# A change to a kernel

A Trainium2 kernel in raw Bass. Each change is traced through the code before it is run; then its result is given, and at the end why.

## The inputs

From the reference program:

~~~python
kernel_name = 'mk_gnn_preln_d4_gnn_r8_c51b7b'
~~~

The reference program's inputs, by name, type and shape:

~~~text
x: float32 [12500, 64]
src: int32 [400000]
dst: int32 [400000]
edge_attr_16: float32 [400000, 16]
edge_attr_64: float32 [400000, 64]
L0_gnn_W_l: float32 [64, 64]
L0_gnn_b_l: float32 [64]
L0_gnn_W_r: float32 [64, 64]
L0_gnn_b_r: float32 [64]
L0_gnn_W_e: float32 [16, 64]
L0_gnn_att: float32 [4, 16]
L0_gnn_bias: float32 [64]
L0_gnn_gamma: float32 [64]
L0_gnn_beta: float32 [64]
L1_gnn_W1: float32 [128, 64]
L1_gnn_b1: float32 [64]
L1_gnn_W2: float32 [64, 64]
L1_gnn_b2: float32 [64]
L2_gnn_W_att1: float32 [144, 144]
L2_gnn_b_att1: float32 [144]
L2_gnn_W_att2: float32 [1, 144]
L2_gnn_b_att2: float32 [1]
L2_gnn_W_lin: float32 [64, 64]
L2_gnn_b_lin: float32 [64]
L2_gnn_W_ih: float32 [192, 64]
L2_gnn_b_ih: float32 [192]
L2_gnn_W_hh: float32 [192, 64]
L2_gnn_b_hh: float32 [192]
L3_gnn_W1: float32 [64, 128]
L3_gnn_b1: float32 [128]
L3_gnn_ln_g: float32 [128]
L3_gnn_ln_b: float32 [128]
L3_gnn_W2: float32 [128, 64]
L3_gnn_b2: float32 [64]
L3_gnn_eps: float32 [1]
~~~

## The kernel

This version passes the check below. Parts that the changes do not touch are left out, as marked.

~~~python
from contextlib import ExitStack, contextmanager
import numpy as np
import concourse.bass as bass
from concourse import mybir
F32 = mybir.dt.float32
BF16 = mybir.dt.bfloat16
I32 = mybir.dt.int32
I16 = mybir.dt.int16
ALU = mybir.AluOpType
ACT = mybir.ActivationFunctionType
AX = mybir.AxisListType
P = 128
D = 64
DE = 16
T = 4
GE = T * P
SLOTS = 4
ATT = 2 * D + DE
REC = 82
# ... lines 20 to 27 left out
HEADS = 4
def at_least(eng, sem, value):
    if not isinstance(value, int) or value > 0:
        eng.wait_ge(sem, value)
def steps(eng, n, body, unroll=SLOTS, end=0, fill=None, filled=0):
    rounds = n // unroll
    assert n % unroll == 0 and rounds > 1 + end
    def one(r, with_fill):
        for k in range(unroll):
            body(r * unroll + k, k, r)
            if with_fill:
                fill(k, r)
    one(0, fill is not None and filled > 0)
    loop_fill = min(filled, rounds - end) if fill is not None else 1
    if loop_fill > 1:
        with eng.Fori(1, loop_fill) as r:
            one(r, True)
    if loop_fill < rounds - end:
        with eng.Fori(loop_fill, rounds - end) as r:
            one(r, False)
    for r in range(rounds - end, rounds):
        one(r, fill is not None and r < filled)
def before(g, k, r, by=1):
    return (g - by, (k - by) % SLOTS, r if k >= by else r - 1)
def after(g, k, r, unroll=SLOTS):
    return (g + 1, (k + 1) % unroll, r if k < unroll - 1 else r + 1)
def stage(f, lag, n, g, k, r, unroll=SLOTS):
    if not isinstance(g, int) or 0 <= g - lag < n:
        f(g - lag, (k - lag) % unroll, r + (k - lag) // unroll)
def pipeline(eng, n, body, late, unroll=SLOTS, fill=None, filled=0):
    steps(eng, n, body, unroll, end=1, fill=fill, filled=filled)
    for g in range(n, n + late):
        body(g, g % unroll, g // unroll)
# ... lines 61 to 82 left out
def bcast(ap, axis, n):
# ... lines 84 to 86 left out
    return a.broadcast_to(shape)
# ... lines 88 to 90 left out
    ROWS[_name] = slice(ROWS["_end"] if ROWS else 0, (ROWS["_end"] if ROWS else 0) + _n)
    ROWS["_end"] = ROWS[_name].stop
def program(nc, x, src, dst, ea16, ea64, rowvec, wtab0, w_e, wtab1, w2, wtab2, watt_e, wgru, bgru, w1, w3, out):
    N, E = x.shape[0], src.shape[0]
    NBLK = -(-N // P)
    NB = NBLK + NBLK % 2
# ... lines 97 to 102 stand in the diff
        def dram(name, shape, dt=F32):
            return nc.dram_tensor(name, shape, dt).ap()
        def sb_in(ctx, name, shape, dt=F32):
            return ctx.enter_context(nc.sbuf_tensor(name, shape, dt))
        def ps_in(ctx, name, shape, dt=F32):
            return ctx.enter_context(nc.psum_tensor(name, shape, dt))
        held = []
        def sem_in(ctx, name):
            held.append(nc.alloc_semaphore(name))
            return held[-1]
# ... lines 113 to 121 left out
        keyp = dram("keyp", (1 + E + PAD,), I32)
        srcp = dram("srcp", (E + PAD,), I32)
        key16 = dram("key16", (E + PAD,), I16)
        lastp = dram("lastp", (E + PAD,), I32)
        startp = dram("startp", (E + PAD,))
        eap = dram("eap", (E + PAD, DE))
        rec = dram("rec", (NG * GE, REC), I32)
        tab0 = dram("tab0", (NB * P, D))
        tab1 = dram("tab1", (NB * P, D))
# ... lines 131 to 136 stand in the diff
        identb = sb("identb", [P, P], BF16)
        iota_b = sb("iota_b", [P, P], BF16)
        pcol = sb("pcol", [P, 1])
        X = sb("X", [P, NB, D])
        H = sb("H", [P, NB, D])
        blk = sb("blk", [P, 2, NG], I32)
        base_node = sb("base_node", [P, 1, NG])
        goff = sb("goff", [P, NG], I32)
# ... lines 145 to 149 left out
        def lent(at, n, dt):
            per = 1 if dt is F32 or dt is I32 else 2
            return raw[:, 2 * at:2 * at + 2 * n // per].bitcast(dt)
        posf = lent((PTW - KEPT) // 2, EPP, F32)
# ... lines 154 to 164 left out
        with phase() as ctx:
# ... lines 166 to 170 left out
            s_id, s_x, s_fill, s_dma, s_ones, s_cast = (sem_in(ctx, n) for n in (
# ... lines 172 to 174 left out
            def _(pool):
                pool.memset(ident[:], 0.0).then_inc(s_id, 1)
                pool.wait_ge(s_id, 1)
                pool.affine_select(out=ident[:], in_=ident[:], compare_op=ALU.not_equal, fill=1.0, base=0,
                                   pattern=[[-1, P]], channel_multiplier=1).then_inc(s_id, 1)
                pool.iota(ii[:], [[1, P]], base=0, channel_multiplier=0).then_inc(s_id, 1)
                pool.iota(pi[:], [[0, 1]], base=0, channel_multiplier=1).then_inc(s_id, 1)
            @block.vector
            def _(dve):
# ... lines 184 to 188 left out
                dve.memset(ones[:], 1.0).then_inc(s_ones, 1)
# ... lines 190 to 193 left out
                dve.tensor_copy(identb[:], ident[:]).then_inc(s_cast, 1)
            @block.sync
            def _(sp):
                sp.dma_start(rows[:], rowvec.partition_broadcast(P)).then_inc(s_dma, 16)
                sp.wait_ge(s_x, 1)
                sp.dma_start(X[:, 0:NBLK - 1, :], x[0:P * (NBLK - 1), :].rearrange("(b p) d -> p b d", p=P)).then_inc(s_dma, 16)
                sp.dma_start(X[0:last_rows, NBLK - 1, :], x[P * (NBLK - 1):N, :]).then_inc(s_dma, 16)
                sp.dma_start(keyp[1:1 + E].rearrange("(a b) -> a b", a=16), dst.rearrange("(a b) -> a b", a=16)).then_inc(s_dma, 16)
                sp.dma_start(srcp[0:E].rearrange("(a b) -> a b", a=16), src.rearrange("(a b) -> a b", a=16)).then_inc(s_dma, 16)
                sp.wait_ge(s_fill, 4)
                sp.dma_start(keyp[1 + E:1 + E + PAD].rearrange("(p c) -> p c", p=P), fk[:, 0:8]).then_inc(s_dma, 16)
                sp.dma_start(keyp[0:1].rearrange("(p c) -> p c", p=1), fk[0:1, 0:1]).then_inc(s_dma, 16)
                sp.dma_start(srcp[E:E + PAD].rearrange("(p c) -> p c", p=P), fk[:, 8:16]).then_inc(s_dma, 16)
                sp.dma_start(eap[E:E + PAD, :].rearrange("(p c) d -> p (c d)", p=P), z16[:]).then_inc(s_dma, 16)
                sp.dma_start(lastp[E:E + PAD].rearrange("(p c) -> p c", p=P), fk[:, 0:8]).then_inc(s_dma, 16)
                sp.dma_start(startp[E:E + PAD].rearrange("(p c) -> p c", p=P), fk[:, 8:16].bitcast(F32)).then_inc(s_dma, 16)
                sp.dma_start(key16[E:E + PAD].rearrange("(p c) -> p c", p=P), fk16[:]).then_inc(s_dma, 16)
                sp.wait_ge(s_dma, 16 * 12)
        with phase() as ctx:
# ... lines 213 to 228 left out
            prevk = posf.bitcast(I32)
            nextk = raw[:, PTW - 2 * EPP:PTW].bitcast(I32)
# ... lines 231 to 238 left out
            digit = sb_in(ctx, "digit", [P, 1], I32)
            shift = sb_in(ctx, "shift", [P, 2])
            bound = sb_in(ctx, "bound", [P, 4])
            chunk = sb_in(ctx, "chunk", [P, 1], I32)
            firstk = sb_in(ctx, "firstk", [P, 1])
            begin = sb_in(ctx, "begin", [P, NR])
            small = [sb_in(ctx, f"small{o}", [P, 6, P]) for o in range(2)]
# ... lines 246 to 255 stand in the diff
            ps_f = ps_in(ctx, "ps_f", [P, 512])
            s_k, s_nb, s_gi, s_sel, s_pre, s_dv, s_rows, s_kk = (sem_in(ctx, n) for n in (
                "keys_landed", "neighbours_landed", "group_iota", "selectors", "prepared", "derived", "derived_stored", "keys_kept"))
            s_fr, s_chunk, s_piece, s_lb, s_ct = (sem_in(ctx, n) for n in (
                "first_keys_spread", "chunk_found", "chunk_gathered", "bounds_found", "counts_spread"))
            s_m1, s_sum, s_tot, s_sm, s_past, s_psg, s_tab = (sem_in(ctx, n) for n in (
                "block_mask", "column_sums", "prefix_sums", "table_steps", "past_ready", "group_sums", "group_sums_read"))
# ... lines 263 to 268 stand in the diff
            s_rz, s_rm, s_rec = (sem_in(ctx, n) for n in ("record_zeroed", "record_marked", "records_set"))
            n_rec = -(-NG * T // RUN)
            with nc.Block() as block:
                @block.sync
                def _(sp):
                    sp.dma_start(keys[0], dst.rearrange("(p c) -> p c", p=P)).then_inc(s_k, 16)
                    sp.dma_start(keys[1], src.rearrange("(p c) -> p c", p=P)).then_inc(s_k, 16)
                    sp.dma_start(prevk, keyp[0:E].rearrange("(p c) -> p c", p=P)).then_inc(s_nb, 16)
                    sp.dma_start(nextk, keyp[2:2 + E].rearrange("(p c) -> p c", p=P)).then_inc(s_nb, 16)
                    sp.wait_ge(s_dv, 5)
                    sp.dma_start(lastp[0:E].rearrange("(p c) -> p c", p=P), nextk).then_inc(s_rows, 16)
                    sp.dma_start(startp[0:E].rearrange("(p c) -> p c", p=P), posf).then_inc(s_rows, 16)
                    sp.dma_start(key16[0:E].rearrange("(p c) -> p c", p=P), key16s).then_inc(s_rows, 16)
                    sp.wait_ge(s_rows, 48)
                    sp.dma_start(eap[0:E, :].rearrange("(a b) d -> a (b d)", a=64), ea16.rearrange("(a b) d -> a (b d)", a=64)).then_inc(s_eap, 16)
                    sp.wait_ge(s_rm, 1)
                    places = rec.rearrange("(p r) c -> p r c", p=P)
# ... lines 286 to 296 stand in the diff
                        pool.wait_ge(s_sel, n)
                    pool.memset(sel_f[:], 0.0).then_inc(s_sel, 1)
                    pool.memset(own[:], 0.0).then_inc(s_sel, 1)
                    pool.memset(pick[:], 0.0).then_inc(s_sel, 1)
                    pool.memset(sub_f[:], -1.0).then_inc(s_sel, 1)
                    pool.wait_ge(s_sel, 4)
                    top_row = 3 * (BR - 1)
                    for d in range(3):
                        chosen(sel_f, BR, 3, -top_row - d, float(256 ** d), 5 + 2 * d)
                        chosen(own, BR, 3, -top_row - d, 1.0, 6 + 2 * d)
                    chosen(pick, BR, 3, -top_row, 1.0, 11)
                    pool.affine_select(out=sub_f[:], in_=sub_f[:], compare_op=ALU.is_ge, fill=0.0, base=0,
                                       pattern=[[-1, P]], channel_multiplier=1).then_inc(s_sel, 1)
# ... lines 310 to 318 left out
                def _(dve):
                    def chain_on(sem):
                        n = 0
                        def do(ins):
                            nonlocal n
                            n += 1
                            ins.then_inc(sem, 1)
                            dve.wait_ge(sem, n)
# ... lines 327 to 335 left out
                    dve.scalar_tensor_tensor(nextk, nextk.bitcast(F32), float(FAR), keys[0], ALU.mult, ALU.add).then_inc(s_dv, 1)
# ... lines 337 to 347 left out
                    dve.wait_ge(s_gi, 1)
# ... lines 349 to 360 left out
                    for i in range(NR):
# ... lines 362 to 366 left out
                        dve.tensor_tensor_scan(below[i][0:K3], ps_all[0:K3, 0:EPP], mask[0:K3, 0], 0.0, ALU.add, ALU.bypass).then_inc(s_tot, 1)
# ... lines 368 to 371 left out
                    dve.scalar_tensor_tensor(bound[:, 3:4], bound[:, 1:2], float(EPP), bound[:, 3:4], ALU.mult, ALU.add).then_inc(s_lb, 1)
                    dve.wait_ge(s_ct, 1)
                    for o in range(2):
                        c, gf, gend, pad, padsum, at = (small[o][:, k, :] for k in range(6))
                        if o == 0:
                            do(dve.tensor_copy(gf, ps_c[:, 0, :]))
                            do(dve.memset(c, 0.0))
                            do(dve.tensor_tensor(c[:, 0:P - 1], gf[:, 1:P], gf[:, 0:P - 1], ALU.subtract))
                        else:
                            do(dve.memset(c, 0.0))
                            do(dve.tensor_copy(c[:, 0:NBLK], ps_c[:, 1, 0:NBLK]))
                        do(dve.tensor_scalar(gf, c, float(GE - 1), None, ALU.add))
                        do(dve.tensor_copy(gi[:, o, :], gf))
                        do(dve.tensor_scalar(gi[:, o, :], gi[:, o, :], 9, None, ALU.arith_shift_right))
                        do(dve.tensor_copy(gf, gi[:, o, :]))
                        do(dve.tensor_tensor_scan(gend, gf, gf, 0.0, ALU.add, ALU.bypass))
                        do(dve.scalar_tensor_tensor(pad, gf, float(GE), c, ALU.mult, ALU.subtract))
                        do(dve.tensor_tensor(at, gend, gf, ALU.subtract))
# ... lines 390 to 396 stand in the diff
                        for c in range(NSL):
                            a, b = 512 * c, min(NG, 512 * c + 512)
                            nt += 1
                            dve.wait_ge(s_psg, nt)
                            at_least(dve, s_tab, nt - 1)
                            do(dve.tensor_scalar(fo[:, a:b], ps_g[:, nt % 2, 0:b - a], float(NB), None, ALU.min))
                            if o == 0:
                                do(dve.tensor_scalar(base_node[:, 0, a:b], fo[:, a:b], float(P), None, ALU.mult))
                            dve.tensor_copy(blk[:, o, a:b], fo[:, a:b]).then_inc(s_tab, 1)
                    dve.wait_ge(s_tab, 2 * NSL)
                    for c in range(NSL):
                        a, b = 512 * c, min(NG, 512 * c + 512)
                        nt += 1
                        dve.wait_ge(s_psg, nt)
# ... lines 411 to 417 stand in the diff
                                                    begin[0:K3, i:i + 1]))
                        whole = below[i].bitcast(I32)
                        do(dve.tensor_scalar(whole[0:K3], below[i][0:K3], begin[0:K3, i:i + 1], None, ALU.add))
                        do(dve.tensor_tensor(whole[0:K3], whole[0:K3], digit[0:K3, 0:1].broadcast_to([K3, EPP]), ALU.arith_shift_right))
                        do(dve.tensor_scalar(whole[0:K3], whole[0:K3], 255, None, ALU.bitwise_and))
# ... lines 423 to 425 left out
                    for i in range(NR):
# ... lines 427 to 431 left out
                        def kept(j, u):
                            b = j + BR * i
                            for h, cs in enumerate(halves):
# ... lines 435 to 437 left out
                                dve.copy_predicated(posf[:, x:y], mask[:, u, x:y].bitcast(I16), ps_all[:, x:y]).then_inc(s_place, 1)
# ... lines 439 to 445 left out
                def _(pe):
                    pe.wait_ge(s_pre, 1)
                    pe.matmul(ps_f[:, 0:P], firstk[:].broadcast_to([P, P]), ident[:], start=True, stop=True).then_inc(s_fr, 1)
                    for i in range(NR):
                        def column_sums(j, u):
# ... lines 451 to 453 left out
                            for a, b in chunks:
                                mm = pe.matmul(ps_all[0:K3, a:b], band[:, bass.ds(j * 3, K3)], mask[:, u, a:b],
                                               start=isinstance(j, int) and j == 0, stop=isinstance(j, int) and j == per[i] - 1)
                            mm.then_inc(s_sum, 1)
                        by_two(pe, per[i], column_sums)
                    pe.wait_ge(s_tot, NR)
                    for i in range(NR):
                        pe.matmul(ps_c[:, 1, BR * i:BR * i + per[i]], below[i][0:K3, EPP - 1:EPP].broadcast_to([K3, P]), pick[0:K3, 0:per[i]],
                                  start=True, stop=True)
                    pe.wait_ge(s_lb, 1)
                    pe.matmul(ps_c[:, 0, :], bound[:, 3:4].broadcast_to([P, P]), ident[:], start=True, stop=True).then_inc(s_ct, 1)
                    pe.wait_ge(s_past, 1)
                    nt = 0
                    for o, w in ((0, None), (1, None), (0, 1)):
                        for c in range(NSL):
                            a, b = 512 * c, min(NG, 512 * c + 512)
                            nt += 1
                            at_least(pe, s_tab, nt - 2)
# ... lines 472 to 477 stand in the diff
                            b = j + BR * i
                            pe.wait_ge(s_m2, b + 1)
                            for h, cs in enumerate(halves):
                                at_least(pe, s_place, b * len(halves) - (len(halves) - 1 - h))
                                for x, y in cs:
                                    pe.matmul(ps_all[:, x:y], sub[:], mask[:, u, x:y], start=True, stop=False)
                                    mm = pe.matmul(ps_all[:, x:y], sel[0:K3, bass.ds(j, 1)].broadcast_to([K3, P]), dig[i][0:K3, x:y], start=False, stop=True)
                                mm.then_inc(s_rank[h], 1)
                        by_two(pe, per[i], places)
        ACC = sb("ACC", [P, NB + 1, HEADS * (D // HEADS + 1)])
        def in_place_of_h(ctx, *buffers):
            views, used = [], 0
            lent = SLOTS * T * sum(width for _, width in buffers) <= NB * D
            for name, width in buffers:
                size = SLOTS * T * width
                views.append(H[:].rearrange("p b d -> p (b d)")[:, used:used + size].rearrange("p (k t c) -> p k t c", k=SLOTS, t=T)
                             if lent else sb_in(ctx, name, [P, SLOTS, T, width]))
# ... lines 495 to 498 left out
            def do(ins):
                nonlocal n
                n += 1
                ins.then_inc(sem, 1)
                eng.wait_ge(sem, n)
            return do
        def layer_input(layer):
            with phase() as ctx:
                st = sb_in(ctx, f"ln_stat{layer}", [P, 4, NB])
                epsc = sb_in(ctx, f"ln_eps{layer}", [P, 1])
                s_v, s_var, s_std = (sem_in(ctx, f"{n}{layer}") for n in ("ln_steps", "ln_var_ready", "ln_std_ready"))
# ... lines 510 to 530 left out
        def node_tables(layer, weights, width, n_gather, table, fold=False):
            n_pt = width - n_gather
            PT = PT2 if layer == 2 else PT1
            with phase() as ctx:
# ... lines 535 to 539 left out
                ps_t = ps_in(ctx, f"ps_t{layer}", [P, 2, 512])
                ps_w = ps_in(ctx, f"ps_w{layer}", [P, 2, 512])
                s_w, s_one, s_fold, s_hb, s_t, s_hT, s_mm, s_st, s_p0, s_r, s_p1, s_pt = (sem_in(ctx, f"{n}{layer}") for n in (
                    "weights_landed", "ones_row", "weights_folded", "block_copied", "block_turned", "turned_copied", "rows_ready", "rows_staged",
                    "first_part", "first_rest", "second_part", "rows_kept"))
                s_out = [sem_in(ctx, f"rows_stored{layer}_{k}") for k in range(2)]
                with nc.Block() as block:
# ... lines 547 to 557 left out
                    def _(dve):
                        dve.memset(hT[D:D + 1, :, :], 1.0).then_inc(s_one, 1)
                        if fold:
                            dve.wait_ge(s_w, 16)
                            dve.tensor_tensor(w[0:D, D:2 * D], w[0:D, D:2 * D], w[0:D, 0:D], ALU.subtract).then_inc(s_fold, 1)
# ... lines 563 to 565 left out
                        def keep(b, k, r):
                            dve.wait_ge(s_st, b + 1)
                            part = [PT[:, bass.ds(b, 1), i, 0:n_pt].rearrange("p a d -> p (a d)") for i in range(3)]
                            settle(dve)
                            dve.tensor_copy(part[0], ps_w[:, k, n_gather:width]).then_inc(s_p0, 1)
                            dve.wait_ge(s_p0, b + 1)
                            at_least(dve, s_pt, b)
                            dve.tensor_tensor(rest[:], ps_w[:, k, n_gather:width], part[0], ALU.subtract).then_inc(s_r, 1)
                            dve.wait_ge(s_r, b + 1)
                            settle(dve)
                            dve.tensor_copy(part[1], rest[:]).then_inc(s_p1, 1)
                            dve.wait_ge(s_p1, b + 1)
                            dve.tensor_tensor(part[2], rest[:], part[1], ALU.subtract).then_inc(s_pt, 1)
                        one_ahead(dve, NB, (copy, -1), (keep, 0))
                    @block.tensor
                    def _(pe):
# ... lines 582 to 584 left out
                        def body(b, k, r):
# ... lines 586 to 588 left out
                            pe.transpose(ps_t[0:D, k, 0:P], hb[:, k, :], ident[:]).then_inc(s_t, 1)
# ... lines 590 to 604 left out
        def attention(layer, order, table, heads, width, we, n_val):
            R = table.shape[1]
            PT = PT2 if layer == 2 else PT1
            VC = n_val // heads + 1
# ... lines 609 to 612 left out
            with phase() as ctx:
# ... lines 614 to 623 left out
                else:
                    rs = sbl("rs", [P, SLOTS, T, REC], I32)
# ... lines 626 to 629 left out
                if layer == 0:
                    G, oh, Gv = in_place_of_h(ctx, (f"G{layer}", R), (f"oh{layer}", P), (f"Gv{layer}", R))
                else:
                    G, oh = in_place_of_h(ctx, (f"G{layer}", R), (f"oh{layer}", P))
# ... lines 634 to 654 left out
                V = sbl("V", [P, T, heads, VC])
# ... lines 656 to 663 left out
                ps_a = ps_in(ctx, f"ps_a{layer}", [P, 512])
                zv = [ps_z[:, b, 0:tpb * width].rearrange("p (t c) -> p t c", t=tpb) for b in range(banks)]
                s_w, s_mi, s_eac = seml("ea_weights"), seml("maxima_set"), seml("ea_together")
                s_ld = [seml(f"edges_landed{k}_") for k in range(SLOTS)]
# ... lines 668 to 679 left out
                with nc.Block() as block:
# ... lines 681 to 725 left out
                    def _(dve):
# ... lines 727 to 735 left out
                        def onehot(g, k, r):
# ... lines 737 to 817 left out
                        def keep(g, k, r):
                            acc = ACC[:, bass.ds(blocks[0], 1), 0:heads * VC].rearrange("p a (h c) -> p (a h) c", h=heads)
                            dve.wait_ge(s_corr, g + 1)
                            at_least(dve, s_done, g)
                            dve.tensor_tensor(acc, acc, bcast(corr[:, k % 2], 2, VC), ALU.mult).then_inc(s_sc, 1)
                            dve.wait_ge(s_sc, g + 1)
                            dve.wait_ge(s_acc, g + 1)
                            dve.tensor_tensor(acc, acc, ps_a[:, 0:heads * VC].rearrange("p (h c) -> p h c", h=heads), ALU.add).then_inc(s_done, 1)
# ... lines 826 to 852 left out
                    def _(pe):
                        pe.wait_ge(s_w, 16 * T)
                        pe.wait_ge(s_sel, 1)
                        def turn(g, k, r):
# ... lines 857 to 859 left out
                            for t in range(T):
                                mm = pe.transpose(ps_oh[:, t, :], ohb[:, q, t, :], identb[:])
# ... lines 862 to 868 left out
                            mm = pe.transpose(ps_ea[0:T * DE, 0:P], ea[:, k], ident[:])
                            mm.then_inc(s_eaP, 1)
                        def turn_scores(g, k, r):
                            pe.wait_ge(s_lp, g + 1)
                            at_least(pe, s_lTc, g)
                            for t in range(T):
                                mm = pe.transpose(ps_lT[0:2 * heads, t * P:(t + 1) * P], lgp[:, t].rearrange("p a h -> p (a h)"), identb[:])
# ... lines 876 to 890 left out
                        def key_rows(g, k, r):
                            blk_g = pe.value_load(blk[0:1, order, bass.ds(g, 1)], min_val=0, max_val=NB)
                            pe.wait_ge(s_ohN, g + 1)
                            for t in range(T):
                                for i in range(3):
                                    mm = pe.matmul(zv[t // tpb][:, t % tpb, :], ohN[:, k, t, :], PT[:, bass.ds(blk_g, 1), i, 0:width].rearrange("p a c -> p (a c)"),
                                                   start=False, stop=(i == 2 and t % tpb == tpb - 1))
                            mm.then_inc(s_z, 1)
                        def edge_maxima(g, k, r):
# ... lines 900 to 902 left out
                            for t in range(T):
                                for i in range(2):
                                    mm = pe.matmul(ps_m[:, t * heads:(t + 1) * heads], ohN[:, k, t, :], mnp[:, i], start=(i == 0), stop=(i == 1))
# ... lines 906 to 993 left out
        def source_attention():
            U = AHEAD
            R, width, v0 = ATT + D, ATT, ATT
            VC = D + 1
            PT = PT2
            att = rows[:, ROWS["w_att2"]]
            tpb = T // 2
            with phase() as ctx:
# ... lines 1002 to 1045 left out
                with nc.Block() as block:
# ... lines 1047 to 1085 left out
                    def _(dve):
# ... lines 1087 to 1135 left out
                        def keep(g, k, r, b):
                            acc = ACC[:, bass.ds(b, 1), 0:VC].rearrange("p a c -> p (a c)")
                            dve.wait_ge(s_corr, g + 1)
                            dve.wait_ge(s_acc, g + 1)
                            at_least(dve, s_done, g)
                            settle(dve)
                            dve.scalar_tensor_tensor(acc, acc, corr[:, k % SLOTS:k % SLOTS + 1], ps_a[:, k % 2, 0:VC], ALU.mult, ALU.add).then_inc(s_done, 1)
# ... lines 1143 to 1161 left out
                    def _(pe):
# ... lines 1163 to 1174 left out
                        def key_rows(g, k, r):
                            blk_g = pe.value_load(blk[0:1, 1, bass.ds(g, 1)], min_val=0, max_val=NB)
                            pe.wait_ge(s_ohN, g + 1)
                            for t in range(T):
                                for i in range(3):
                                    mm = pe.matmul(zv[t // tpb][:, t % tpb, :], ohN[:, k % SLOTS].rearrange("n (p t) -> n t p", t=T)[:, t, :],
# ... lines 1181 to 1183 left out
                        def spread(g, k, r):
                            pe.wait_ge(s_hi, g + 1)
                            at_least(pe, s_mn, g)
                            for t in range(T):
                                mm = pe.matmul(lbv[:, t, :], hi[:, t:t + 1].broadcast_to([P, P]), identb[:], start=True, stop=True)
                            mm.then_inc(s_lb, 1)
                        def edge_maxima(g, k, r):
                            pe.wait_ge(s_mn, g + 1)
                            at_least(pe, s_d0, g)
                            for t in range(T):
                                mm = pe.matmul(ps_m[:, t:t + 1], ohN[:, k % SLOTS].rearrange("n (p t) -> n t p", t=T)[:, t, :], mn[:],
                                               start=True, stop=True)
                            mm.then_inc(s_me, 1)
                        def node_sums(g, k, r):
                            pe.wait_ge(s_oh, g + 1)
                            at_least(pe, s_done, g - 1)
                            for t in range(T):
                                mm = pe.matmul(ps_a[:, k % 2, 0:VC], oh[:, k % SLOTS, t, :], G[:, k % SLOTS, t, v0:R + 1],
# ... lines 1202 to 1223 left out
                    def _(act):
# ... lines 1225 to 1232 left out
                        def features(g, k, r):
# ... lines 1234 to 1327 left out
        def segment_max():
            with phase() as ctx:
# ... lines 1330 to 1338 left out
                zr = sb_in(ctx, "m_zr", [P, T, D])
                zT = sb_in(ctx, "m_zT", [D, GE])
                S = sb_in(ctx, "m_S", [D, 2, GE])
                Sx = sb_in(ctx, "m_Sx", [P, T, D + 1])
                ps_z = ps_in(ctx, "m_ps_z", [P, T, P])
                ps_t = ps_in(ctx, "m_ps_t", [P, GE])
                ps_m = ps_in(ctx, "m_ps_m", [P, GE])
                ps_s = ps_in(ctx, "m_ps_s", [P, T, P])
                ps_a = ps_in(ctx, "m_ps_a", [P, 512])
# ... lines 1348 to 1351 left out
                s_ld = [sem_in(ctx, f"m_edges_landed{k}") for k in range(SLOTS)]
# ... lines 1353 to 1355 left out
                PT = PT1
                filler = scatter_fill(ctx, 1, 2 * ROUNDS, (1,), (3,), (1,), NSTEP - 2 * ROUNDS)
                with nc.Block() as block:
# ... lines 1359 to 1392 left out
                    def _(dve):
                        dve.memset(Sx[:], 1.0).then_inc(s_one, 1)
                        def onehots(g, k, r):
                            dve.wait_ge(s_ld[k], (r + 1) * (16 * N_LOADS))
                            at_least(dve, s_kr, g - 1)
                            settle(dve)
                            dve.tensor_scalar(ohN[:, k % 2], row[:, k], base_node[:, 0, bass.ds(g, 1)], pcol[:],
                                              ALU.subtract, ALU.is_equal).then_inc(s_ohN, 1)
                        def last_edges(g, k, r):
                            at_least(dve, s_ohL, g)
                            dve.tensor_scalar(lol[:], last[:, k], base_node[:, 0, bass.ds(g, 1)], None, ALU.subtract).then_inc(s_lol, 1)
# ... lines 1404 to 1417 left out
                        def add(g, k, r):
# ... lines 1419 to 1421 left out
                            dve.tensor_tensor(z[:], ps_z[:, :, 0:D], G[:, k], ALU.add).then_inc(s_z, 1)
                        def keep(g, k, r):
                            blk_g = dve.value_load(blk[0:1, 0, bass.ds(g, 1)], min_val=0, max_val=NB)
                            acc = ACC[:, bass.ds(blk_g, 1), 0:D + 1].rearrange("p a c -> p (a c)")
                            dve.wait_ge(s_acc, g + 1)
                            at_least(dve, s_done, g)
                            dve.tensor_tensor(acc, acc, ps_a[:, 0:D + 1], ALU.add).then_inc(s_done, 1)
# ... lines 1429 to 1438 left out
                    def _(pe):
                        pe.wait_ge(s_w, 16)
                        def turn_hidden(g, k, r):
                            pe.wait_ge(s_zr, g + 1)
                            at_least(pe, s_zT, g)
                            settle(pe)
                            for t in range(T):
                                mm = pe.transpose(ps_t[0:D, :].rearrange("d (p t) -> d t p", t=T)[:, t, :], zr[:, t, :], ident[:])
                            mm.then_inc(s_tp, 1)
                        def messages(g, k, r):
# ... lines 1449 to 1452 left out
                        def key_rows(g, k, r):
                            blk_g = pe.value_load(blk[0:1, 0, bass.ds(g, 1)], min_val=0, max_val=NB)
                            pe.wait_ge(s_ohN, g + 1)
                            at_least(pe, s_z, g)
                            for t in range(T):
                                for i in range(3):
                                    mm = pe.matmul(ps_z[:, t, 0:D], ohN[:, k % 2].rearrange("n (p t) -> n t p", t=T)[:, t, :], PT[:, bass.ds(blk_g, 1), i, 0:D].rearrange("p a c -> p (a c)"),
                                                   start=(i == 0), stop=(i == 2))
                            mm.then_inc(s_kr, 1)
                        def turn_scanned(g, k, r):
# ... lines 1463 to 1466 left out
                            for t in range(T):
                                mm = pe.transpose(ps_s[:, t, 0:D], S[:, q, :].rearrange("d (p t) -> d t p", t=T)[:, t, :], ident[0:D, 0:D])
                            mm.then_inc(s_st, 1)
                        def values(g, k, r):
# ... lines 1471 to 1473 left out
                            for t in range(T):
                                mm = pe.matmul(ps_a[:, 0:D + 1], ohL[:, k, t, :], Sx[:, t, :], start=(t == 0), stop=(t == T - 1))
                            mm.then_inc(s_acc, 1)
# ... lines 1477 to 1484 left out
                    def _(act):
                        act.wait_ge(s_one, 1)
                        def hidden_turned(g, k, r):
                            act.wait_ge(s_tp, g + 1)
                            at_least(act, s_msg, g)
                            act.copy(zT[:], ps_t[0:D, :]).then_inc(s_zT, 1)
                        def scanned(g, k, r):
                            act.wait_ge(s_st, g + 1)
                            at_least(act, s_acc, g)
                            act.copy(Sx[:, :, 0:D], ps_s[:, :, 0:D]).then_inc(s_Sx, 1)
                        def relu(g, k, r):
                            act.wait_ge(s_z, g + 1)
                            at_least(act, s_tp, g)
                            act.activation(zr[:], z[:], ACT.Relu).then_inc(s_zr, 1)
                        def body(*at):
                            stage(hidden_turned, 1, NG, *at)
                            stage(scanned, 2, NG, *at)
                            stage(relu, 0, NG, *at)
# ... lines 1503 to 1509 stand in the diff
                lo = sb_in(ctx, "g_lo", [P, T])
# ... lines 1511 to 1548 stand in the diff
                            at_least(dve, s_acc, g - 1)
                            for t in range(T):
                                ins = dve.tensor_scalar(oh[:, q, t, :], iota_b[:], lo[:, t:t + 1], None, ALU.is_equal)
                            ins.then_inc(s_oh, 1)
                            dve.wait_ge(s_g[k], (r + 1) * (16 * T))
                            dve.wait_ge(s_e, g + 1)
# ... lines 1555 to 1575 stand in the diff
                        def relu(g, k, r):
                            act.wait_ge(s_z, g + 1)
# ... lines 1578 to 1598 stand in the diff
                small = sb_in(ctx, "b_small", [P, 4, D])
                valid = sb_in(ctx, "b_valid", [P, 2])
                junk = sb_in(ctx, "b_junk", [P, P])
                epsc = sb_in(ctx, "b_eps", [P, 1])
                ps = ps_in(ctx, "b_ps", [P, 2, 512])
                s_v, s_sum, s_tot, s_std0, s_std, s_pre, s_gelu = (sem_in(ctx, "b_" + n) for n in (
                    "steps", "sums_ready", "totals", "var_ready", "std_ready", "pre_gelu", "gelu"))
                O, Q = room[:, 0:NB, 0:D], room[:, 0:NB, D:2 * D]
                OL = room[:, NBLK - 1, 0:D]
                acc = ACC[:, 0:NB, :].rearrange("p b (h c) -> p b h c", h=HEADS)
                C = D // HEADS
                with nc.Block() as block:
                    @block.vector
                    def _(dve):
                        do = chain(dve, s_v)
                        do(dve.memset(epsc[:], 1e-5))
                        do(dve.tensor_tensor_reduce(junk[:], ident[:], iota_n[:], 1.0, 0.0, ALU.mult, ALU.add, valid[:, 0:1]))
                        do(dve.tensor_scalar(valid[:, 1:2], valid[:, 0:1], float(last_rows), None, ALU.is_lt))
                        do(dve.tensor_scalar(rd[:], acc[:, :, :, C], 1e-16, None, ALU.add))
# ... lines 1618 to 1624 left out
                        dve.tensor_reduce(small[:, 0], O.rearrange("p b d -> p d b"), AX.X, ALU.add).then_inc(s_sum, 1)
# ... lines 1626 to 1632 left out
                        dve.tensor_reduce(small[:, 2], Q.rearrange("p b d -> p d b"), AX.X, ALU.add).then_inc(s_sum, 1)
                        dve.wait_ge(s_tot, 2)
                        dve.tensor_scalar(small[:, 3], ps[:, 1, 0:D], 1.0 / N, None, ALU.mult).then_inc(s_std0, 1)
# ... lines 1636 to 1644 left out
                    def _(pe):
                        for i in range(2):
                            pe.wait_ge(s_sum, i + 1)
                            pe.matmul(ps[:, i, 0:D], ones[:], small[:, 2 * i], start=True, stop=True).then_inc(s_tot, 1)
                    @block.scalar
                    def _(act):
                        act.wait_ge(s_std0, 1)
                        act.activation(small[:, 0], small[:, 3], ACT.Sqrt, bias=epsc[:]).then_inc(s_std, 1)
                        act.wait_ge(s_pre, 1)
                        act.activation(Q, O, ACT.Gelu).then_inc(s_gelu, 1)
        def finish_max():
            with phase() as ctx:
                s_v = sem_in(ctx, "x_steps")
# ... lines 1658 to 1665 left out
        def finish_gru():
            with phase() as ctx:
# ... lines 1668 to 1676 left out
                ps_t = ps_in(ctx, "r_ps_t", [P, 2, 512])
                ps_w = ps_in(ctx, "r_ps_w", [P, 2, 512])
                (s_w, s_v, s_cp, s_t, s_hmT, s_mm, s_rz, s_t1, s_pre, s_n, s_d1, s_d2, s_d3, s_d4, s_d5, s_x) = (sem_in(ctx, "r_" + q) for q in (
# ... lines 1680 to 1753 left out
        def finish_gine():
            DD = 2 * D
            with phase() as ctx:
# ... lines 1757 to 1764 left out
                ps_t = ps_in(ctx, "f_ps_t", [P, 2, 512])
# ... lines 1766 to 1770 left out
                with nc.Block() as block:
# ... lines 1772 to 1780 left out
                    def _(dve):
# ... lines 1782 to 1789 left out
                        def keep(b, k, r):
                            dve.wait_ge(s_mm, b + 1)
                            settle(dve)
                            dve.tensor_copy(room[:, bass.ds(b, 1), 0:DD].rearrange("p a d -> p (a d)"), ps_w[:, k, 0:DD]).then_inc(s_y, 1)
# ... lines 1794 to 1931 left out
~~~

## The check

Each version is built for the chip and then run in the instruction-level simulator with its race detector on. The run must end, and the outputs must be finite and agree with the reference within bounds. A version can fail by a data race, a semaphore race, a deadlock, NaN or inf, wrong values, a read of memory that it has not written, or a refusal by the build. The simulator fills memory that was never written with NaN and refuses most reads of bytes that still belong to an earlier tile.

## Change 1, to the kernel above

~~~diff
--- before.py
+++ after.py
@@ -97,6 +97,8 @@
     assert E % (P * SORT_T) == 0 and NB < P and D == x.shape[1]
     NG = (E + NBLK * (GE - 1)) // GE
     NG = -(-NG // AHEAD) * AHEAD
+    NT = (E + NBLK * (P - 1)) // P
+    NT = -(-NT // (SLOTS * T)) * (SLOTS * T)
     EPP = E // P
     last_rows = N - P * (NBLK - 1)
     with ExitStack() as top:
@@ -131,6 +133,7 @@
         tab2 = dram("tab2", (NB * P, ATT + D))
         tab3 = dram("tab3", (NB * P, D))
         keyc = dram("keyc", (NG * GE,), BF16)
+        tiles = dram("tiles", (2, NT), I32)
         ident = sb("ident", [P, P])
         iota_n = sb("iota_n", [P, P])
         ones = sb("ones", [P, P])
@@ -246,10 +249,10 @@
             gi = sb_in(ctx, "gi", [P, 2, P], I32)
             cols = sb_in(ctx, "cols", [P, 2, 2])
             jd = sb_in(ctx, "jd", [P, P])
-            giota_i = sb_in(ctx, "giota_i", [P, NG], I32)
-            giota = sb_in(ctx, "giota", [P, NG])
-            past = sb_in(ctx, "past", [P, 2, NG])
-            fo = sb_in(ctx, "fo", [P, NG])
+            giota_i = sb_in(ctx, "giota_i", [P, max(NG, 512)], I32)
+            giota = sb_in(ctx, "giota", [P, max(NG, 512)])
+            past = sb_in(ctx, "past", [P, 2, max(NG, 512)])
+            fo = sb_in(ctx, "fo", [P, max(NG, 512)])
             ps_all = ps_in(ctx, "ps_all", [P, 3584])
             ps_c = ps_all[:, 0:2 * P].rearrange("p (o b) -> p o b", o=2)
             ps_g = ps_all[:, 512:1536].rearrange("p (k c) -> p k c", k=2)
@@ -263,6 +266,12 @@
             s_dig, s_m2, s_place = (sem_in(ctx, n) for n in ("digits", "place_mask", "places_kept"))
             s_rank = [sem_in(ctx, f"places_{h}") for h in range(len(halves))]
             s_eap = sem_in(ctx, "features_copied")
+            tcol = sb_in(ctx, "tcol", [P, 2])
+            ti = sb_in(ctx, "ti", [P, 2, 2, 512], I32)
+            ps_t = ps_all[:, 1536:2560].rearrange("p (k c) -> p k c", k=2)
+            NTS = -(-NT // 512)
+            s_tp, s_tsum, s_ti = (sem_in(ctx, n) for n in ("tile_blocks_past", "tile_sums", "tile_rows"))
+            s_tst = [sem_in(ctx, f"tile_rows_stored{q}") for q in range(2)]
             NSL = -(-NG // 512)
             RUN = min(80, NB * D // REC)
             rinit = H[:].rearrange("p b d -> p (b d)")[:, 0:RUN * REC].bitcast(I32).rearrange("p (r c) -> p r c", c=REC)
@@ -286,11 +295,18 @@
                     for r in range(0, NG * T, RUN):
                         m = min(RUN, NG * T - r)
                         sp.dma_start(places[:, r:r + m, :], rinit[:, 0:m, :]).then_inc(s_rec, 16)
+                    for c in range(NTS):
+                        a, b = 512 * c, min(NT, 512 * c + 512)
+                        sp.wait_ge(s_ti, c + 1)
+                        for o in range(2):
+                            sp.dma_start(tiles[o:o + 1, a:b], ti[0:1, c % 2, o, 0:b - a]).then_inc(s_tst[c % 2], 16)
                     sp.wait_ge(s_rec, 16 * n_rec)
                     sp.wait_ge(s_eap, 16)
+                    for q in range(2):
+                        at_least(sp, s_tst[q], 32 * ((NTS + 1 - q) // 2))
                 @block.gpsimd
                 def _(pool):
-                    pool.iota(giota_i[:], [[1, NG]], base=0, channel_multiplier=0).then_inc(s_gi, 1)
+                    pool.iota(giota_i[:], [[1, max(NG, 512)]], base=0, channel_multiplier=0).then_inc(s_gi, 1)
                     def chosen(tile, j, step, base, value, n):
                         pool.affine_select(out=tile[:], in_=tile[:], compare_op=ALU.not_equal, fill=value, base=base,
                                            pattern=[[step, j]], channel_multiplier=1).then_inc(s_sel, 1)
@@ -390,7 +406,7 @@
                         do(dve.tensor_scalar(at, at, float(GE), None, ALU.mult))
                         do(dve.tensor_tensor_reduce(jd[:], gend, ident[:], 1.0, 0.0, ALU.mult, ALU.add, cols[:, o, 0:1]))
                         do(dve.tensor_tensor_reduce(jd[:], pad, ident[:], 1.0, 0.0, ALU.mult, ALU.add, cols[:, o, 1:2]))
-                        do(dve.tensor_scalar(past[:, o, :], giota[:], cols[:, o, 0:1], None, ALU.is_ge))
+                        do(dve.tensor_scalar(past[:, o, 0:NG], giota[:, 0:NG], cols[:, o, 0:1], None, ALU.is_ge))
                     dve.memset(jd[:], 1.0).then_inc(s_past, 1)
                     nt = 0
                     for o in range(2):
@@ -411,7 +427,29 @@
                         do(dve.scalar_tensor_tensor(fo[:, a:b], giota[:, a:b], float(GE), ps_g[:, nt % 2, 0:b - a], ALU.mult, ALU.subtract))
                         do(dve.tensor_scalar(fo[:, a:b], fo[:, a:b], float(E), None, ALU.min))
                         dve.tensor_copy(goff[:, a:b], fo[:, a:b]).then_inc(s_tab, 1)
-                    at = small[1][:, 5, :]
+                    c, gf, gend, pad, padsum, at = (small[1][:, k, :] for k in range(6))
+                    do(dve.tensor_scalar(padsum, c, float(P - 1), None, ALU.add))
+                    do(dve.tensor_copy(gi[:, 0, :], padsum))
+                    do(dve.tensor_scalar(gi[:, 0, :], gi[:, 0, :], 7, None, ALU.arith_shift_right))
+                    do(dve.tensor_copy(padsum, gi[:, 0, :]))
+                    do(dve.tensor_tensor_scan(gend, padsum, padsum, 0.0, ALU.add, ALU.bypass))
+                    do(dve.scalar_tensor_tensor(pad, gf, float(T), padsum, ALU.mult, ALU.subtract))
+                    do(dve.tensor_tensor_reduce(jd[:], gend, ident[:], 1.0, 0.0, ALU.mult, ALU.add, tcol[:, 0:1]))
+                    do(dve.tensor_tensor_reduce(jd[:], pad, ident[:], 1.0, 0.0, ALU.mult, ALU.add, tcol[:, 1:2]))
+                    dve.wait_ge(s_tab, 3 * NSL)
+                    for c in range(NTS):
+                        a, b = 512 * c, min(NT, 512 * c + 512)
+                        q, m = c % 2, b - a
+                        at_least(dve, s_tsum, c - 1)
+                        dve.tensor_scalar(past[:, q, 0:m], giota[:, 0:m], float(a), tcol[:, 0:1], ALU.add, ALU.is_ge).then_inc(s_tp, 1)
+                        dve.wait_ge(s_tsum, c + 1)
+                        at_least(dve, s_tst[q], 32 * (c // 2))
+                        do(dve.tensor_scalar(ti[:, q, 0, 0:m], ps_t[:, 0, 0:m], float(NB), None, ALU.min))
+                        at_least(dve, s_ti, c)
+                        do(dve.scalar_tensor_tensor(fo[:, 0:m], giota[:, 0:m], float(a), ps_t[:, 1, 0:m], ALU.add, ALU.add))
+                        do(dve.tensor_scalar(fo[:, 0:m], fo[:, 0:m], float(P), float((NG * T - 1) * P), ALU.mult, ALU.min))
+                        dve.tensor_copy(ti[:, q, 1, 0:m], fo[:, 0:m]).then_inc(s_ti, 1)
+                    dve.wait_ge(s_ti, NTS)
                     for i in range(NR):
                         n = per[i]
                         do(dve.tensor_tensor_reduce(jd[0:K3, 0:n], at[0:K3, BR * i:BR * i + n], own[0:K3, 0:n], 1.0, 0.0, ALU.mult, ALU.add,
@@ -472,6 +510,12 @@
                             lhs = ones[:] if w is None else cols[:, 0, 1:2].broadcast_to([P, P])
                             pe.matmul(ps_g[:, nt % 2, 0:b - a], lhs, past[:, o, a:b], start=True, stop=True).then_inc(s_psg, 1)
                     pe.wait_ge(s_tab, 3 * NSL)
+                    for c in range(NTS):
+                        m = min(NT, 512 * c + 512) - 512 * c
+                        pe.wait_ge(s_tp, c + 1)
+                        at_least(pe, s_ti, c)
+                        pe.matmul(ps_t[:, 0, 0:m], ones[:], past[:, c % 2, 0:m], start=True, stop=True)
+                        pe.matmul(ps_t[:, 1, 0:m], tcol[:, 1:2].broadcast_to([P, P]), past[:, c % 2, 0:m], start=True, stop=True).then_inc(s_tsum, 1)
                     pe.wait_ge(s_dig, NR)
                     for i in range(NR):
                         def places(j, u):
@@ -1503,7 +1547,9 @@
                         filler.first(act)
                         pipeline(act, NG, body, 2, fill=lambda k, r: filler.keys(act, k, r), filled=filler.rounds - 1)
         def segment_sum():
+            NGT = NT // T
             with phase() as ctx:
+                tab = lent(0, 2 * NT, I32).rearrange("p (o n) -> p o n", o=2)
                 rs = sb_in(ctx, "g_rs", [P, SLOTS, T, REC], I32)
                 ea = rs[:].bitcast(F32)[:, :, :, EA64:EA64 + D]
                 G = sb_in(ctx, "g_G", [P, SLOTS, T, D])
@@ -1511,38 +1557,44 @@
                 oh = sb_in(ctx, "g_oh", [P, 2, T, P])
                 z = sb_in(ctx, "g_z", [P, 2, T, D])
                 zr = sb_in(ctx, "g_zr", [P, 2, T, D])
-                ps_a = ps_in(ctx, "g_ps_a", [P, 2, 512])
+                ps_a = ps_in(ctx, "g_ps_a", [P, 2, T, P])
                 ps_e = ps_in(ctx, "g_ps_e", [P, 2, 512])
-                s_lo, s_oh, s_e, s_z, s_zr, s_acc, s_done = (sem_in(ctx, "g_" + n) for n in (
-                    "local_key", "onehot", "features_moved", "rows_added", "messages", "group_sums", "group_done"))
+                s_tab, s_lo, s_oh, s_e, s_z, s_zr, s_acc, s_done = (sem_in(ctx, "g_" + n) for n in (
+                    "tables", "local_key", "onehot", "features_moved", "rows_added", "messages", "tile_sums", "tile_done"))
                 s_ld = [sem_in(ctx, f"g_edges_landed{k}") for k in range(SLOTS)]
                 s_g = [sem_in(ctx, f"g_gathered{k}") for k in range(SLOTS)]
                 with nc.Block() as block:
                     @block.sync
                     def _(sp):
+                        for o in range(2):
+                            sp.dma_start(tab[0:1, o, :], tiles[o:o + 1, :]).then_inc(s_tab, 16)
+                        sp.wait_ge(s_tab, 32)
                         def body(g, k, r):
                             at_least(sp, s_e, g - SLOTS + 1)
                             at_least(sp, s_lo, g - SLOTS + 1)
                             settle(sp)
                             at_least(sp, s_g[k], r * (16 * T))
                             settle(sp)
-                            sp.dma_start(rs[:, k], rec[bass.ds(g * GE, GE), :].rearrange("(p t) c -> p t c", p=P)).then_inc(s_ld[k], 16)
-                        steps(sp, NG, body)
+                            for t in range(T):
+                                e = sp.value_load(tab[0:1, 1, bass.ds(g * T + t, 1)], min_val=0, max_val=(NG * T - 1) * P)
+                                sp.dma_start(rs[:, k, t, :], rec[bass.ds(e, P), :]).then_inc(s_ld[k], 16)
+                        steps(sp, NGT, body)
                     @block.gpsimd
                     def _(pool):
                         def body(g, k, r):
                             at_least(pool, s_z, g - SLOTS + 1)
-                            pool.wait_ge(s_ld[k], (r + 1) * 16)
+                            pool.wait_ge(s_ld[k], (r + 1) * (16 * T))
                             settle(pool)
                             for t in range(T):
                                 pool.indirect_dma_start(G[:, k, t, :], None, tab3,
                                                         bass.IndirectOffsetOnAxis(ap=rs[:, k, t, 1:2], axis=0)).then_inc(s_g[k], 16)
-                        steps(pool, NG, body)
+                        steps(pool, NGT, body)
                     @block.vector
                     def _(dve):
+                        dve.wait_ge(s_tab, 32)
                         def group(g, k, r):
                             q = k % 2
-                            dve.wait_ge(s_ld[k], (r + 1) * 16)
+                            dve.wait_ge(s_ld[k], (r + 1) * (16 * T))
                             at_least(dve, s_oh, g)
                             dve.tensor_copy(lo[:], rs[:, k, :, 0]).then_inc(s_lo, 1)
                             dve.wait_ge(s_lo, g + 1)
@@ -1555,21 +1607,23 @@
                             at_least(dve, s_zr, g - 1)
                             dve.tensor_tensor(z[:, q], ps_e[:, q, 0:T * D].rearrange("p (t d) -> p t d", t=T), G[:, k], ALU.add).then_inc(s_z, 1)
                         def keep(g, k, r):
-                            blk_g = dve.value_load(blk[0:1, 1, bass.ds(g, 1)], min_val=0, max_val=NB)
-                            acc = ACC[:, bass.ds(blk_g, 1), 0:D].rearrange("p a c -> p (a c)")
-                            dve.wait_ge(s_acc, g + 1)
-                            at_least(dve, s_done, g)
-                            dve.tensor_tensor(acc, acc, ps_a[:, k % 2, 0:D], ALU.add).then_inc(s_done, 1)
+                            for t in range(T):
+                                blk_t = dve.value_load(tab[0:1, 0, bass.ds(g * T + t, 1)], min_val=0, max_val=NB)
+                                acc = ACC[:, bass.ds(blk_t, 1), 0:D].rearrange("p a c -> p (a c)")
+                                if t == 0:
+                                    dve.wait_ge(s_acc, g + 1)
+                                at_least(dve, s_done, g * T + t)
+                                dve.tensor_tensor(acc, acc, ps_a[:, k % 2, t, 0:D], ALU.add).then_inc(s_done, 1)
                         def body(g, k, r):
                             group(g, k, r)
                             if not (isinstance(g, int) and g == 0):
                                 keep(g - 1, (k - 1) % SLOTS, r if k else r - 1)
-                        steps(dve, NG, body)
-                        keep(NG - 1, SLOTS - 1, NG // SLOTS - 1)
+                        steps(dve, NGT, body)
+                        keep(NGT - 1, SLOTS - 1, NGT // SLOTS - 1)
                     @block.scalar
                     def _(act):
                         def features(g, k, r):
-                            act.wait_ge(s_ld[k], (r + 1) * 16)
+                            act.wait_ge(s_ld[k], (r + 1) * (16 * T))
                             at_least(act, s_z, g - 1)
                             settle(act)
                             act.copy(ps_e[:, k % 2, 0:T * D].rearrange("p (t d) -> p t d", t=T), ea[:, k]).then_inc(s_e, 1)
@@ -1578,21 +1632,21 @@
                             at_least(act, s_acc, g - 1)
                             act.activation(zr[:, k % 2], z[:, k % 2], ACT.Relu).then_inc(s_zr, 1)
                         def body(*at):
-                            stage(features, -1, NG, *at)
-                            stage(relu, 0, NG, *at)
+                            stage(features, -1, NGT, *at)
+                            stage(relu, 0, NGT, *at)
                         features(0, 0, 0)
-                        pipeline(act, NG, body, 0)
+                        pipeline(act, NGT, body, 0)
                     @block.tensor
                     def _(pe):
                         def body(g, k, r):
                             q = k % 2
                             pe.wait_ge(s_oh, g + 1)
                             pe.wait_ge(s_zr, g + 1)
-                            at_least(pe, s_done, g - 1)
-                            for t in range(T):
-                                mm = pe.matmul(ps_a[:, q, 0:D], oh[:, q, t, :], zr[:, q, t, :], start=(t == 0), stop=(t == T - 1))
+                            at_least(pe, s_done, g * T - T)
+                            for t in range(T):
+                                mm = pe.matmul(ps_a[:, q, t, 0:D], oh[:, q, t, :], zr[:, q, t, :], start=True, stop=True)
                             mm.then_inc(s_acc, 1)
-                        steps(pe, NG, body)
+                        steps(pe, NGT, body)
         def finish_gat():
             with phase() as ctx:
                 rd = sb_in(ctx, "b_rd", [P, NB, HEADS])
~~~

### Trace

1. The hunks in order.
- Program head: adds `NT`, a tile count rounded up to `SLOTS * T` = 16.
- DRAM: adds `tiles`, shape (2, NT), I32.
- Sort-phase buffers: `giota_i`, `giota`, `past` and `fo` become at least 512 wide.
- Sort-phase additions: `tcol`, `ti`, the view `ps_t` = `ps_all[:, 1536:2560]`, `NTS`, and semaphores `s_tp`, `s_tsum`, `s_ti`, `s_tst[2]`.
- SP and Pool: SP stores `ti` into `tiles` and waits `s_tst` at the end. The Pool iota is widened.
- DVE: `past` is sliced to NG, then a tile-table computation goes in before the `begin` step.
- PE: two matmuls per table chunk, before `pe.wait_ge(s_dig, NR)`.
- `segment_sum`: loops run over NGT = NT/4. Each slot has four record loads at table rows, `ps_a` is [P, 2, T, P], and the keep runs per tile.

2. Is the arithmetic right? For o = 1, `small[1]` holds `c` (edges per block), `gf` (groups of 512) and `at` (the block's start row). The new lines give tiles = (c + 127) >> 7, `gend` as their running sum, and `pad` = 4*gf - tiles.
For tile j, the blocks past are those with gend <= j, so their count is j's block. The row is (j + sum of past pads) * 128.
Example: c = 130, 600. Then tiles are 2, 5; gf is 1, 2; pad is 2, 3. Tile 2 has block 0 past, so its row is (2+2)*128 = 512, which is block 1's `at`. Tile 6 gives (6+2)*128 = 1024, whose 88 edges finish block 1 (512 + 600 = 1112).
At j = 7 all 128 partitions are past, and min with NB gives the spare row of ACC. The row clamps to (NG*T-1)*P, and a 128-row read from there ends at NG*GE exactly. Sum of ceil(c/128) is at most (E + 127*NBLK)//128, so NT is enough.

3. Names on DVE: `c, gf, gend, pad, padsum, at = ...` reads `c` before `for c in range(NTS)` rebinds it. `at` is not written, so the later `at[0:K3, ...]` sees the same values as before. `gi[:, 0, :]` is scratch by then. Could `fo` still be read by the `goff` copy? `dve.wait_ge(s_tab, 3 * NSL)` closes that.

4. Chunk handshake, by hand.
- c = 0: DVE writes `past[:, 0]`, s_tp = 1. PE's earlier reads of `past` are finished, since DVE waited on every `s_psg`. PE waits s_tp >= 1 and writes ps_t 0 and 1, with s_tsum on the second matmul. TensorE matmuls complete in program order by the Trainium skill's tensor page, so both have landed. DVE reads, then s_ti = 1.
- c = 1: `past[:, 1]` may be written while PE is in chunk 0, a different slot. PE waits s_ti >= 1 before overwriting `ps_t`.
- c = 2: DVE waits s_tsum >= 1 before refilling `past[:, 0]`, and s_tst[0] >= 32, which is both stores of chunk 0.
- `fo` is reused after `at_least(dve, s_ti, c)`.

No two accesses are left loose here.

5. Banks: `ps_all` is 3584 fp32 wide, 7 banks. Columns 1536 to 2559 are banks 3 and 4, 512 each, so one output fits one bank. `ps_g` is in banks 1 and 2, `ps_c` in bank 0. Could PE write bank 4 while DVE reads bank 3? DVE reads only after s_tsum, and PE goes on only after s_ti. The later rank matmuls wait s_dig, which lies beyond DVE's chunk loop. No bank conflict.

6. Stores: SP waits s_ti >= c+1 and issues two DMAs on `s_tst[c % 2]`. The second chunk on that semaphore starts only after DVE saw 32, so no partial counts mix. End waits for NTS = 1 are 32 and 0; for NTS = 3 they are 64 and 32. All NT columns of both rows are thus written and landed.
Can SP stall before these stores? It first waits `s_rm`, whose producer is among lines left out. DVE needs the stores only from c = 2 on. Nothing printed shows a cycle.

7. Operand forms: `tensor_scalar(ti..., ps_t..., min)` writes int32 in SBUF from fp32 PSUM. `scalar_tensor_tensor` has one PSUM tensor input, within the one-PSUM-input rule. Values are integers under 2^24 for any plausible E, so the fp32 steps are exact. Widened `giota` must be filled over all its columns; its copy from `giota_i` is left out.

8. `tab = lent(0, 2 * NT, I32)` takes raw[:, 0:4*NT] of two-byte elements. Does it overlay anything live? `segment_sum` has no PT read, and its gather uses DRAM `tab3`. `finish_gine` writes `room` itself in `keep`. The size of `raw` is left out. SP writes partition 0 of both rows and waits 32; DVE has its own `wait_ge(s_tab, 32)`. These are the only two readers.

9. Record loads: each DMA puts row e+p on partition p, slot [k, t]. The old mapping was p*T + t. `lo`, the gather offsets, `ea` and `oh` all index the same [p, t], so the edge set is permuted consistently, and one-hot sums ignore order.
Semaphore: four DMAs give 64 per use, and all three waiters use (r+1)*64. For reuse at g = 4, SP waits s_e >= 1, s_lo >= 1 and s_g[0] >= 64. Those prove that ACT, DVE and Pool have each passed the old wait and read the slot. No increment of the next round can meet an old wait.

10. PSUM and keep: `ps_a` is 2*4*128*4 = 4096 bytes, one bank per q. Four start=True matmuls hit disjoint columns of one bank. Does the later start destroy an earlier output? The PSUM page says that `first_mm` clears bits, not data, and nothing accumulates afterwards. PE at g waits s_done >= 4g - 4. Keep(g-2) ends at 4(g-1) = 4g - 4, so the bank is free. At g = 2 that is 4, the end of keep(0).
Keep(g), tile t waits s_done >= 4g + t, which is exactly the number of adds before it, so two tiles of one block are ordered. The last keep(NGT-1) brings s_done to NT.

11. Progress: DVE body g runs group(g), needing PE at g-2 through `s_acc` >= g-1, then keep(g-1), needing s_acc >= g. PE at g-1 needs keep(g-3), already issued. No cycle. NGT is a multiple of 4, so `n % unroll == 0` holds. `pipeline` needs more than two rounds, i.e. NT >= 48, which any sizeable E gives.

12. Build limits: sort-phase SBUF grows by 8 KiB for `ti`, 8 bytes for `tcol`, and at most 10 KiB for the five widened rows. The total cannot be formed. SP and DVE now hold 16 `value_load`s per loop body plus 16 in the unrolled first round. The Trainium skill does not give the register budget, so a refusal stays possible but unshown.

13. Weighing: no certain fault was found. The riskiest new access is the per-tile read-modify-write of ACC at a table-driven block, closed by `at_least(dve, s_done, g * T + t)`, with the table itself closed by `dve.wait_ge(s_tab, 32)`. The residual risk is space or registers at build. The forecast is a pass.

Verdict before the run: it passes the check (chance of passing: 77 in 100).

### Result

The version passed the check.

## Why change 1 passed

A near version failed with a semaphore race:

~~~text
SemaphoreRace: DVE (I-543) waits for semaphore $129 tile_rows_stored >= 32, which can be met by SP (I-178) (incremented it to 16), SP (I-179) (incremented it to 32) and also by SP (I-181) (incremented it to 48), SP (I-182) (incremented it to 64): on hardware the wait may pass after either.
~~~

From that version to this one:

~~~diff
--- before.py
+++ after.py
@@ -271,5 +271,6 @@
             ps_t = ps_all[:, 1536:2560].rearrange("p (k c) -> p k c", k=2)
             NTS = -(-NT // 512)
-            s_tp, s_tsum, s_ti, s_tst = (sem_in(ctx, n) for n in ("tile_blocks_past", "tile_sums", "tile_rows", "tile_rows_stored"))
+            s_tp, s_tsum, s_ti = (sem_in(ctx, n) for n in ("tile_blocks_past", "tile_sums", "tile_rows"))
+            s_tst = [sem_in(ctx, f"tile_rows_stored{q}") for q in range(2)]
             NSL = -(-NG // 512)
             RUN = min(80, NB * D // REC)
@@ -299,8 +300,9 @@
                         sp.wait_ge(s_ti, c + 1)
                         for o in range(2):
-                            sp.dma_start(tiles[o:o + 1, a:b], ti[0:1, c % 2, o, 0:b - a]).then_inc(s_tst, 16)
+                            sp.dma_start(tiles[o:o + 1, a:b], ti[0:1, c % 2, o, 0:b - a]).then_inc(s_tst[c % 2], 16)
                     sp.wait_ge(s_rec, 16 * n_rec)
                     sp.wait_ge(s_eap, 16)
-                    sp.wait_ge(s_tst, 32 * NTS)
+                    for q in range(2):
+                        at_least(sp, s_tst[q], 32 * ((NTS + 1 - q) // 2))
                 @block.gpsimd
                 def _(pool):
@@ -442,5 +444,5 @@
                         dve.tensor_scalar(past[:, q, 0:m], giota[:, 0:m], float(a), tcol[:, 0:1], ALU.add, ALU.is_ge).then_inc(s_tp, 1)
                         dve.wait_ge(s_tsum, c + 1)
-                        at_least(dve, s_tst, 32 * (c - 1))
+                        at_least(dve, s_tst[q], 32 * (c // 2))
                         do(dve.tensor_scalar(ti[:, q, 0, 0:m], ps_t[:, 0, 0:m], float(NB), None, ALU.min))
                         at_least(dve, s_ti, c)
~~~

The weak spot is the reuse of the two `ti` slots. SP stores each chunk with two DMAs, and DVE must not refill slot `q = c % 2` until both stores of chunk c-2 have landed. The line that keeps this right is `at_least(dve, s_tst[q], 32 * (c // 2))`, with stores incrementing `s_tst[c % 2]`.

By hand: at c = 2 DVE waits `s_tst[0]` >= 32. Only chunk 0's two stores can have incremented it, because chunk 2's stores sit behind `sp.wait_ge(s_ti, c + 1)`, which DVE raises after this wait.

The near version used one `s_tst` and `at_least(dve, s_tst, 32 * (c - 1))`. At c = 2 that is also >= 32, but chunk 1's stores may already be in flight, since chunk 1's `s_ti` was raised earlier. The message names this: SP I-178 and I-179 bring the count to 32, I-181 and I-182 to 64, and either pair can meet the wait; likely chunks 0 and 1. `ti` slot 0 could then be overwritten while chunk 0's store still reads it.

The message shows the fault, and the Trainium skill's DMA page gives a remedy: one semaphore per in-flight slot, because the stream's later DMAs can fill the count.

The trace in hindsight. The forecast was right. Steps 4 and 6 decided it: step 6 says "the second chunk on that semaphore starts only after DVE saw 32", which is the property the near version lacked.

Step 12 is false in "SP and DVE now hold 16 `value_load`s per loop body plus 16 in the unrolled first round". SP matches that, but DVE's `steps(dve, NGT, body)` unrolls four bodies whose first, at g = 0, skips `keep`: 12 loads in the first round, 16 per loop round, and 4 more in the final `keep`.

Step 4 is false in "`past[:, 1]` may be written while PE is in chunk 0": DVE reaches that write only after its own `dve.wait_ge(s_tsum, c + 1)` at c = 0, and `s_tsum` rises on the last matmul of chunk 0. The order is stricter than the step says, so its conclusion stands.

Steps 6 (`s_rm`), 7 (the `giota` copy), 8 (size of `raw`) and 12 (space) rested on left-out lines, and step 12's doubt about registers on a budget that the Trainium skill does not give. The pass settles these for the build and simulator; the chip was not run.

To carry over. When a change adds a double-buffered DMA store loop, check the completion semaphore of each slot, its own or shared: every increment that the reuse wait does not count must be ordered after that wait, or after the increments that the wait counts.
